# A change to a kernel

A Trainium2 kernel in raw Bass. Each change is traced through the code before it is run; then its result is given, and at the end why.

## The inputs

From the reference program:

~~~python
kernel_name = 'mk_perceiver_d1_seqx_r4_47a45c'
~~~

The reference program's inputs, by name, type and shape:

~~~text
x: float32 [16, 64, 256]
ctx_1024: float32 [16, 256, 256]
L0_xattn_Wq: float32 [256, 256]
L0_xattn_bq: float32 [256]
L0_xattn_Wk: float32 [256, 256]
L0_xattn_bk: float32 [256]
L0_xattn_Wv: float32 [256, 256]
L0_xattn_bv: float32 [256]
L0_xattn_Wo: float32 [256, 256]
L0_xattn_bo: float32 [256]
L0_attn_W_qkv: float32 [768, 256]
L0_attn_b_qkv: float32 [768]
L0_attn_W_lat: float32 [16, 16]
L0_attn_b_lat: float32 [16]
L0_attn_W_proj: float32 [256, 256]
L0_attn_b_proj: float32 [256]
L0_ffn_router_w: float32 [256, 8]
L0_ffn_router_b: float32 [8]
L0_ffn_expert_up: float32 [8, 1024, 256]
L0_ffn_expert_down: float32 [8, 256, 1024]
~~~

## The kernel

This version passes the check below. Parts that the changes do not touch are left out, as marked.

~~~python
from contextlib import ExitStack
import numpy as np
import concourse.bass as bass
from concourse import mybir
F32 = mybir.dt.float32
BF16 = mybir.dt.bfloat16
U32 = mybir.dt.uint32
ALU = mybir.AluOpType
ACT = mybir.ActivationFunctionType
AX_X = mybir.AxisListType.X
P = 128
B, L, D = 16, 64, 256
LC = 256
H = 16
HD = D // H
T = B * L // P
BT = P // L
KC = D // P
G = 4
NJ = KC * G
E, DFF = 8, 1024
FC = DFF // P
EPS = 1e-5
SCALE = HD ** -0.5
MASKED = -1e30
EVALS = 6
JD = 3
NEWTON = 24
OFF_BY = 1e-6
C3 = 3.0
SLOTS = [
    [("B", "clip0"), ("F", "stats")],
    [("B", "clip1"), ("C", "turn2"), ("F", "norm")],
    [("B", "weights0"), ("C", "attend2"), ("F", "queries")],
# ... lines 35 to 45 left out
LAG = {"F": 0, "B": 2, "C": 3}
BANKS = {
# ... lines 48 to 55 left out
FILLS = {bank: [(stage, name) for steps in SLOTS for stage, step in steps
                for name, at in BANKS.get(step, {}).items() if at == bank] for bank in range(8)}
WHERE = {name: (bank, k, stage) for bank, fills in FILLS.items() for k, (stage, name) in enumerate(fills)}
def fills_till(name, t):
    bank, k, stage = WHERE[name]
    ahead = [LAG[stage] - LAG[other] + (i <= k) for i, (other, _) in enumerate(FILLS[bank])]
    if isinstance(t, int):
        return sum(min(max(t + x, 0), T) for x in ahead)
    return len(ahead) * t + sum(ahead)
LEVELS = [2] + [7] * (EVALS - 1)
def level(it, b, k):
    return sum(2 * LEVELS[i] for i in range(it)) + b * LEVELS[it] + k + 1
PER = {"update_step": 2 * sum(LEVELS), "start_step": 2 * 8, "stats": 2, "clip": 2,
       "sum_act": 2 * EVALS, "sum_dve": 2 * EVALS, "off_step": 4}
ZEROED = 5
A0, A1, A2 = -0.0272, 1.527, 1.368
SLOPE = 24.0
def program(nc, a, out, debug=None):
    with ExitStack() as ctx:
        def sb(name, shape, dt=F32):
            return ctx.enter_context(nc.sbuf_tensor(name, shape, dt))
        sems = {}
        def sem(name):
            if name not in sems:
                sems[name] = ctx.enter_context(nc.semaphore(name))
            return sems[name]
        def due(name, t, k=1):
            return sem(name), PER.get(name, 1) * t + k
        bank = [ctx.enter_context(nc.psum_tensor(f"bank{i}", [P, 512], F32)) for i in range(8)]
        def ps(name):
            return bank[WHERE[name][0]]
        def full(name, t):
            return sem(f"bank{WHERE[name][0]}_full"), fills_till(name, t)
        def filled(name):
            return sem(f"bank{WHERE[name][0]}_full"), 1
        def emptied(name):
            return sem(f"bank{WHERE[name][0]}_free"), 1
        def read_out(name, t):
            return sem(f"bank{WHERE[name][0]}_free"), fills_till(name, t)
        def wait_free(pe, name, t):
            before = fills_till(name, t) - 1
            if not (isinstance(before, int) and before == 0):
                pe.wait_ge(sem(f"bank{WHERE[name][0]}_free"), before)
        wq = sb("wq", [P, KC, D])
        wk = sb("wk", [P, KC, D])
# ... lines 101 to 111 left out
        blatv = sb("blatv", [P, D])
        bpr = sb("bpr", [P, D])
        brr = sb("brr", [P, E])
        ident = sb("ident", [P, P])
        parity = sb("parity", [P, 2])
        wbias = sb("wbias", [P, L])
        order8 = sb("order8", [P, E])
        nhalf = sb("nhalf", [P, 1])
        phalf = sb("phalf", [P, NJ])
        zeros = sb("zeros", [P, LC])
# ... lines 122 to 128 left out
        vz = [sb(f"vz{i}", [P, 2 * BT, 2, D]) for i in range(2)]
        s_sb = [sb(f"scores{i}", [P, BT, NJ, LC]) for i in range(2)]
# ... lines 131 to 154 left out
        vz2 = sb("vz2", [L, BT, 2, D])
# ... lines 156 to 163 left out
        xn3 = sb("xn3", [P, D])
        xn3T = sb("xn3T", [P, KC, P])
        logits = sb("logits", [P, T, E])
        ex3 = sb("ex3", [P, T, E])
        probs = sb("probs", [P, T, E])
        rt_a = sb("rt_a", [P, T, E])
        rt_b = sb("rt_b", [P, T, E])
        chosen = sb("chosen", [P, 2, T, E])
        rt_r = sb("rt_r", [P, 8, T])
        x_all = sb("x_all", [P, T * D])
        xT_all = sb("xT_all", [P, KC, T * P])
        comb = sb("comb", [P, T * E])
        wup = [sb(f"wup{i}", [P, KC, DFF]) for i in range(2)]
        wdn = [sb(f"wdn{i}", [P, FC, D]) for i in range(2)]
        x_d = a["x"].rearrange("(t p) d -> t p d", p=P)
        c_d = a["ctxT"].rearrange("(c p) n -> p c n", p=P)
        out_d = out.rearrange("(t p) d -> p t d", p=P)
        up_d = a["upT"].rearrange("e (c p) f -> p c e f", p=P)
        dn_d = a["downT"].rearrange("e (c p) d -> p c e d", p=P)
        def w_d(name):
            return a[name].rearrange("(c p) n -> p c n", p=P)
        loads_q = [(wq, w_d("wq")), (bqk, a["bqk"]), (parity, a["parity"]), (ident, a["ident"]), (bor, a["bo"])]
        loads_kv = [(wk, w_d("wk")), (wv, w_d("wv")), (bvr, a["bv"])]
        loads_back = [(wo, w_d("wo")), (wqkv, w_d("wqkv")), (wproj, w_d("wproj")), (wlat, a["wlat"]),
                      (wr, w_d("wr")), (bqkv, a["bqkv"]), (blatk, a["blatk"]), (blatv, a["blatv"]),
                      (bpr, a["bproj"]), (brr, a["br"]), (wbias, a["wbias"]), (order8, a["order8"])]
        block = ctx.enter_context(nc.Block())
        def whole(x):
            return x[tuple(slice(None) for _ in x.shape)]
        def sp_front(sp, n, i):
            t = 2 * n + i
            if not (isinstance(n, int) and n == 0):
                sp.wait_ge(*due("xb", t - 2))
                sp.wait_ge(*due("xn1", t - 2))
                sp.wait_ge(*full("v1", t - 2))
            sp.dma_start(xin[i][:, :], x_d[bass.ds(t, 1), :, :].rearrange("t p d -> p (t d)")).then_inc(sem(f"x_in{i}"), 16)
            sp.dma_start(ctxT[i][:, :, :], c_d[:, :, bass.ds(t * (BT * LC), BT * LC)]).then_inc(sem(f"ctx_in{i}"), 16)
        def ln_stats(dve, n, x, t):
            dve.bn_stats(out=ln[n]["st"][:, :], in_=x).then_inc(sem(f"ln{n}_stats"), 1)
            dve.wait_ge(*due(f"ln{n}_stats", t))
            parted(dve)
            dve.bn_aggr(out=ln[n]["mv"][:, :], in_=ln[n]["st"][:, :]).then_inc(sem(f"ln{n}_mean"), 1)
        def ln_rstd(pool, n, t):
            pool.wait_ge(*due(f"ln{n}_mean", t))
            parted(pool)
            pool.tensor_scalar(ln[n]["ve"][:, :], ln[n]["mv"][:, 1:2], EPS, 1.0, ALU.add, ALU.mult).then_inc(sem(f"ln{n}_var"), 1)
            pool.wait_ge(*due(f"ln{n}_var", t))
            pool.tensor_tensor(ln[n]["rstd"][:, :], ln[n]["ve"][:, :], nhalf[:, :], op=ALU.pow).then_inc(sem(f"ln{n}_rstd"), 1)
        def ln_apply(dve, n, y, x, t, done):
            dve.wait_ge(*due(f"ln{n}_rstd", t))
            dve.tensor_scalar(y, x, ln[n]["mv"][:, 0:1], ln[n]["rstd"][:, :], ALU.subtract, ALU.mult).then_inc(sem(done), 1)
        def after_first(t):
            return not (isinstance(t, int) and t == 0)
        mm = nc.tensor.matmul
        def transposed(dst, src):
            for c in range(KC):
                last = nc.tensor.transpose(dst[:, c * P:(c + 1) * P], src[:, c * P:(c + 1) * P], ident[:, :])
            return last
        def times(dst, xT, w, width=D):
            for c in range(KC):
                last = mm(dst[:, 0:width], xT[:, c, :], w[:, c, :], start=(c == 0), stop=(c == KC - 1))
            return last
        def parted(eng):
            eng.sem_inc(sem(f"parted_{eng.engine.name}"), 1)
        def pe_front(pe, step, t, n, i):
# ... lines 229 to 232 left out
            if step == "queries":
                pe.wait_ge(*read_out("xnT", t))
                wait_free(pe, "q", t)
                for c in range(KC):
# ... lines 237 to 271 left out
        def pe_back(pe, step, t, i):
# ... lines 273 to 372 left out
                transposed(ps("x3T"), xn3).then_inc(*filled("x3T"))
            if step == "logits":
                pe.wait_ge(*read_out("x3T", t))
                wait_free(pe, "rt", t)
                times(ps("rt"), xn3T, wr, E).then_inc(*filled("rt"))
        def flat(x):
            return x.rearrange("p a b -> p (a b)")
        def flat3(x):
            return x.rearrange("p a b c -> p (a b c)")
        def act_front(act, step, t, i):
            if step == "norm":
                act.wait_ge(*full("xnT", t))
                if after_first(t):
                    act.wait_ge(*full("q", t - 1))
                act.activation(flat(xn1T[:, :, :]), ps("xnT")[:, 0:D], ACT.Copy).then_inc(*emptied("xnT"))
            if step == "keys":
                for c in range(KC):
# ... lines 390 to 394 left out
            if step.startswith("scores"):
                for m in (2 * int(step[-1]), 2 * int(step[-1]) + 1):
                    b, g = divmod(m, G)
                    act.wait_ge(*full(f"s{m}", t))
                    act.activation(flat(s_sb[i][:, b, 2 * g:2 * g + 2, :]), ps(f"s{m}")[:, :], ACT.Copy).then_inc(*emptied(f"s{m}"))
        def act_back(act, step, t, i):
            if step in ("weights0", "weights1"):
# ... lines 402 to 406 left out
            if step == "attend":
                act.wait_ge(*full("av", t))
                if after_first(t):
                    act.wait_ge(*full("wo", t - 1))
                act.activation(flat(oT[:, :, :]), ps("av")[:, 0:D], ACT.Copy).then_inc(*emptied("av"))
            if step == "norm2":
                act.wait_ge(*full("x2T", t))
                if after_first(t):
                    act.wait_ge(*full("v", t - 1))
                act.activation(flat(xn2T[:, :, :]), ps("x2T")[:, 0:D], ACT.Copy).then_inc(*emptied("x2T"))
            if step == "qkv":
                act.wait_ge(*full("v", t))
# ... lines 419 to 424 left out
            if step == "latent":
                act.wait_ge(*full("kl", t))
                if after_first(t):
                    for g in range(G):
                        act.wait_ge(*full(f"l{g}", t - 1))
                act.activation(flat(klT[:, :, :]), ps("kl")[:, 0:D], ACT.Identity, bias=blatk[:, :]).then_inc(*emptied("kl"))
            if step == "exp2":
                act.wait_ge(*due("shifted2", t))
                act.activation(flat3(e2[:, :, :, :]), flat3(e2[:, :, :, :]), ACT.Exp).then_inc(sem("exp2"), 1)
            if step == "turn2":
                for g in range(G):
                    act.wait_ge(*full(f"u{g}", t))
                    if g == 0 and after_first(t):
                        act.wait_ge(*full("av2", t - 1))
                    act.activation(flat(a2T[:, g, :, :]), ps(f"u{g}")[0:L, :], ACT.Copy).then_inc(*emptied(f"u{g}"))
            if step == "attend2":
                act.wait_ge(*full("av2", t))
                if after_first(t):
                    act.wait_ge(*full("pr", t - 1))
                act.activation(flat(o2T[:, :, :]), ps("av2")[:, 0:D], ACT.Copy).then_inc(*emptied("av2"))
            if step == "router":
                act.wait_ge(*full("x3T", t))
                if after_first(t):
                    act.wait_ge(*full("rt", t - 1))
                    act.wait_ge(*due("xT_kept", t - 1))
                act.activation(flat(xn3T[:, :, :]), ps("x3T")[:, 0:D], ACT.Copy).then_inc(*emptied("x3T"))
        def act_evals(act, it, b, t, i):
            if it == 0:
                act.wait_ge(*due("start_step", t, 8 * b + 8))
                if after_first(t):
                    act.wait_ge(*due("sum_act", t, b - 1))
            else:
                act.wait_ge(*due("update_step", t, level(it - 1, b, LEVELS[it - 1] - 1)))
            for j in range(JD, NJ):
                last = act.activation(junk[:, b, j, :], s_sb[i][:, b, j, :], ACT.Relu, bias=u_it[:, it, b, j:j + 1],
                                      accum_out=f_it[:, it, b, j:j + 1])
            last.then_inc(sem("sum_act"), 1)
        def masked_queries(dve, dst, name, bias):
            for c in range(KC):
                for par in range(2):
                    last = dve.tensor_scalar(dst[:, c, :, par, :], ps(name)[:, c * P:(c + 1) * P].rearrange("p (b q) -> p b q", b=BT),
                                             bias[:, c:c + 1], parity[:, par:par + 1], ALU.add, ALU.mult)
            return last
        def heads_of(x, par):
            return x.rearrange("p (h two d) -> p h two d", two=2, d=HD)[:, :, par, :]
# ... lines 470 to 494 left out
        def dve_back(dve, step, t, n, i):
# ... lines 496 to 505 left out
            if step == "out":
                dve.wait_ge(*full("wo", t))
                dve.wait_ge(*due("xb", t))
                dve.tensor_tensor(x1[:, :], ps("wo")[:, 0:D], xb[i][:, :], op=ALU.add).then_inc(*emptied("wo"))
                dve.wait_ge(*read_out("wo", t))
                ln_stats(dve, 1, x1[:, :], t)
            if step == "norm2":
# ... lines 513 to 527 left out
            if step == "windows":
                for g in range(G):
# ... lines 530 to 532 left out
                    dve.tensor_tensor(a2[:, g, :, :], ps(f"l{g}")[:, 0:BT * KC * L].rearrange("p (n k) -> p n k", k=L),
                                      wbias[:, :].unsqueeze(1).to_broadcast([P, BT * KC, L]), op=ALU.add).then_inc(*emptied(f"l{g}"))
                for g in range(G):
                    dve.wait_ge(*read_out(f"l{g}", t))
                dve.tensor_reduce(mx2[:, :, :], a2[:, :, :, :], axis=AX_X, op=ALU.max).then_inc(sem("max2"), 1)
            if step == "sum2":
                dve.wait_ge(*due("exp2", t))
                dve.tensor_reduce(sm2[:, :, :], e2[:, :, :, :], axis=AX_X, op=ALU.add).then_inc(sem("sum2"), 1)
                dve.wait_ge(*due("sum2", t))
                dve.reciprocal(rs2[:, :, :], sm2[:, :, :]).then_inc(sem("rsum2"), 1)
            if step == "proj":
                dve.wait_ge(*full("pr", t))
                dve.wait_ge(*due("x1b", t))
                if after_first(t):
                    dve.wait_ge(*due("x_kept", t - 1))
                dve.tensor_tensor(x2[:, :], ps("pr")[:, 0:D], x1b[:, :], op=ALU.add).then_inc(*emptied("pr"))
                dve.wait_ge(*read_out("pr", t))
                ln_stats(dve, 2, x2[:, :], t)
            if step == "norm3":
                ln_apply(dve, 2, xn3[:, :], x2[:, :], t, "xn3")
            if step == "logits":
                dve.wait_ge(*full("rt", t))
                dve.tensor_tensor(logits[:, bass.ds(t, 1), :].rearrange("p t e -> p (t e)"), ps("rt")[:, 0:E], brr[:, :], op=ALU.add).then_inc(*emptied("rt"))
        def dve_stats(dve, b, t, i):
            for g in range(G):
                dve.wait_ge(*read_out(f"s{b * G + g}", t))
            for j in range(NJ):
                last = dve.bn_stats(out=st[i][:, b, j, :], in_=s_sb[i][:, b, j, :])
            last.then_inc(sem("stats"), 1)
        def dve_eval(dve, it, b, j, t, i):
            if j == 0:
                if it == 0:
                    dve.wait_ge(*due("start_step", t, 8 * b + 8))
                    if after_first(t):
                        dve.wait_ge(*due("sum_dve", t, b - 1))
                else:
                    dve.wait_ge(*due("update_step", t, level(it - 1, b, LEVELS[it - 1] - 1)))
            ins = dve.scalar_tensor_tensor(out=junk[:, b, j, :], in0=s_sb[i][:, b, j, :], scalar=u_it[:, it, b, j:j + 1],
                                           in1=zeros[:, :], op0=ALU.add, op1=ALU.max, accum_out=f_it[:, it, b, j:j + 1])
            if j == JD - 1:
                ins.then_inc(sem("sum_dve"), 1)
# ... lines 574 to 606 left out
        def dve_general(dve, t, i):
            dve.wait_ge(*due("update_step", t, level(EVALS - 1, 1, LEVELS[-1] - 1)))
            dve.tensor_scalar(off16[:, :], f_it[:, EVALS - 1, :, :].rearrange("p b j -> p (b j)"), 1.0, 1.0, ALU.subtract, ALU.mult).then_inc(sem("off_step"), 1)
            dve.wait_ge(*due("off_step", t, 1))
            dve.tensor_tensor(off16b[:, :], off16[:, :], off16[:, :], op=ALU.mult).then_inc(sem("off_step"), 1)
            dve.wait_ge(*due("off_step", t, 2))
            dve.tensor_reduce(off[:, :], off16b[:, :], axis=AX_X, op=ALU.max).then_inc(sem("off_step"), 1)
        def dve_general_run(dve, t, i):
            dve.wait_ge(*due("off_all", t))
            dve.tensor_scalar(flag[:, :], offmax[:, :], OFF_BY, 1.0, ALU.is_gt, ALU.mult).then_inc(sem("off_step"), 1)
            dve.wait_ge(*due("off_step", t, 4))
            parted(dve)
# ... lines 619 to 646 left out
        def dve_clip(dve, b, t, i):
            for j in range(NJ):
                last = dve.tensor_scalar(s_sb[i][:, b, j, :], s_sb[i][:, b, j, :], u_it[:, EVALS, b, j:j + 1], 0.0, ALU.add, ALU.max)
            last.then_inc(sem("clip"), 1)
        def pool_start(pool, b, t, i):
            def link(k, ins):
                ins.then_inc(sem("start_step"), 1)
                pool.wait_ge(*due("start_step", t, 8 * b + k))
                parted(pool)
# ... lines 656 to 665 left out
        def pool_front(pool, step, t, n, i):
            if step == "stats":
                ln_rstd(pool, 0, t)
            if step in ("start0", "start1"):
                pool_start(pool, int(step[-1]), t, i)
            if step == "xb":
                pool.wait_ge(sem(f"x_in{i}"), n * 16 + 16)
                if not (isinstance(n, int) and n == 0):
                    pool.wait_ge(*read_out("wo", t - 2))
                pool.tensor_tensor(xb[i][:, :], xin[i][:, :], bor[:, :], op=ALU.add).then_inc(sem("xb"), 1)
        def pool_back(pool, step, t, n, i):
            if step == "out":
                ln_rstd(pool, 1, t)
                pool.tensor_tensor(x1b[:, :], x1[:, :], bpr[:, :], op=ALU.add).then_inc(sem("x1b"), 1)
            if step == "windows":
                pool.wait_ge(*due("max2", t))
# ... lines 682 to 684 left out
            if step == "sum2":
                pool.wait_ge(*due("rsum2", t))
                pool.tensor_tensor(a2[:, :, :, :].rearrange("p g n k -> p (g n) k"), e2[:, :, :, :].rearrange("p g n k -> p (g n) k"),
                                   rs2[:, :, :].rearrange("p g n -> p (g n)").unsqueeze(2).to_broadcast([P, G * BT * KC, L]),
                                   op=ALU.mult).then_inc(sem("weights2"), 1)
            if step == "proj":
                ln_rstd(pool, 2, t)
                pool.tensor_copy(x_all[:, bass.ds(t * D, D)], x2[:, :]).then_inc(sem("x_kept"), 1)
            if step == "router":
                pool.wait_ge(*read_out("x3T", t))
                pool.tensor_copy(xT_all[:, :, bass.ds(t * P, P)], xn3T[:, :, :]).then_inc(sem("xT_kept"), 1)
        def pool_off(pool, t):
            pool.wait_ge(*due("off_step", t, 3))
            parted(pool)
            pool.partition_all_reduce(offmax[:, :], off[:, :], P, bass.bass_isa.ReduceOp.max).then_inc(sem("off_all"), 1)
        def side_steps(slot, front, back, close):
            tiles = {"F": front, "B": back, "C": close}
            return [(stage, step, tiles[stage]) for stage, step in SLOTS[slot] if tiles[stage]]
        def pe_pass(pe, front, main, back, close):
            for slot in range(len(SLOTS)):
                for stage, step, (n, i) in side_steps(slot, front, back, close):
                    if stage == "F":
                        pe_front(pe, step, 2 * n + i, n, i)
                    else:
                        pe_back(pe, step, 2 * n + i, i)
        def act_pass(act, front, main, back, close):
            for slot in range(len(SLOTS)):
                if main and slot < 2 * EVALS:
                    act_evals(act, slot // 2, slot % 2, 2 * main[0] + main[1], main[1])
                for stage, step, (n, i) in side_steps(slot, front, back, close):
                    if stage == "F":
                        act_front(act, step, 2 * n + i, i)
                    else:
                        act_back(act, step, 2 * n + i, i)
# ... lines 719 to 740 left out
        def pool_pass(pool, front, main, back, close):
            for slot in range(len(SLOTS)):
                if main and slot == 2 * EVALS:
                    pool_off(pool, 2 * main[0] + main[1])
                for stage, step, (n, i) in side_steps(slot, front, back, close):
                    if stage == "F":
                        pool_front(pool, step, 2 * n + i, n, i)
                    else:
                        pool_back(pool, step, 2 * n + i, n, i)
        def passes(eng, one_pass):
            one_pass(eng, (0, 0), None, None, None)
            one_pass(eng, (0, 1), (0, 0), None, None)
            eng.wait_ge(sem("w_back"), 16 * len(loads_back))
            one_pass(eng, (1, 0), (0, 1), (0, 0), None)
            one_pass(eng, (1, 1), (1, 0), (0, 1), (0, 0))
            with eng.Fori(2, T // 2) as n:
                one_pass(eng, (n, 0), (n - 1, 1), (n - 1, 0), (n - 2, 1))
                one_pass(eng, (n, 1), (n, 0), (n - 1, 1), (n - 1, 0))
            last = T // 2 - 1
            one_pass(eng, None, (last, 1), (last, 0), (last - 1, 1))
            one_pass(eng, None, None, (last, 1), (last, 0))
            one_pass(eng, None, None, None, (last, 1))
        def dve_route(dve):
            step = [0]
            def link(ins):
                ins.then_inc(sem("route_step"), 1)
                step[0] += 1
                dve.wait_ge(sem("route_step"), step[0])
            def per_tile(k):
                return rt_r[:, k, :]
            def spread(k):
                return rt_r[:, k, :].unsqueeze(2).to_broadcast([P, T, E])
            order = order8[:, :].unsqueeze(1).to_broadcast([P, T, E])
            dve.wait_ge(*read_out("rt", T - 1))
            link(dve.tensor_reduce(per_tile(0), logits[:, :, :], axis=AX_X, op=ALU.max))
            dve.tensor_tensor(rt_a[:, :, :], logits[:, :, :], spread(0), op=ALU.subtract).then_inc(sem("logits_shifted"), 1)
            dve.wait_ge(sem("router_exp"), 1)
            link(dve.tensor_reduce(per_tile(1), ex3[:, :, :], axis=AX_X, op=ALU.add))
            link(dve.reciprocal(per_tile(2), per_tile(1)))
            link(dve.tensor_tensor(probs[:, :, :], ex3[:, :, :], spread(2), op=ALU.mult))
            left = probs
            for k in range(2):
                link(dve.tensor_reduce(per_tile(3 + 2 * k), left[:, :, :], axis=AX_X, op=ALU.max))
                link(dve.tensor_tensor(rt_b[:, :, :], left[:, :, :], spread(3 + 2 * k), op=ALU.is_equal))
                link(dve.tensor_tensor(ex3[:, :, :], rt_b[:, :, :], order, op=ALU.mult))
                link(dve.tensor_reduce(per_tile(4 + 2 * k), ex3[:, :, :], axis=AX_X, op=ALU.max))
                link(dve.tensor_tensor(chosen[:, k, :, :], order, spread(4 + 2 * k), op=ALU.is_equal))
                if k == 0:
                    link(dve.scalar_tensor_tensor(out=rt_a[:, :, :], in0=chosen[:, 0, :, :], scalar=-2.0, in1=probs[:, :, :],
                                                  op0=ALU.mult, op1=ALU.add))
                    left = rt_a
            link(dve.tensor_tensor(rt_b[:, :, :], chosen[:, 0, :, :], chosen[:, 1, :, :], op=ALU.add))
            link(dve.tensor_tensor(comb[:, :].rearrange("p (t e) -> p t e", t=T), rt_b[:, :, :], probs[:, :, :], op=ALU.mult))
        HT = T // 2
        hT = [s_sb[i][:, :, :, :].rearrange("p b j k -> p (b j k)").rearrange("p (f n) -> p f n", f=FC) for i in range(2)]
        def expert_loop(eng, half_up, half_down):
            def two(r, first):
                for i in range(2):
                    for h in range(2):
                        half_up(eng, r, i, h)
                        if h == 1:
                            half_down(eng, r, i, 0)
                        elif i == 1:
                            half_down(eng, r, 0, 1)
                        elif not first:
                            half_down(eng, r - 1, 1, 1)
            two(0, True)
            with eng.Fori(1, E // 2) as r:
                two(r, False)
            half_down(eng, E // 2 - 1, 1, 1)
        def pe_up(pe, r, i, h):
            q = 4 * r + (2 * i + h)
            first = isinstance(r, int) and i == 0 and h == 0
            if h == 0:
                pe.wait_ge(sem(f"w_exp{i}"), r * 32 + 32)
            for f in range(FC):
                if not (first and f < 4):
                    pe.wait_ge(sem("hidden"), q * FC + (f - 3))
                for kk in range(KC):
                    last = mm(bank[f % 4][:, :], wup[i][:, kk, f * P:(f + 1) * P], xT_all[:, kk, h * 512:(h + 1) * 512],
                              start=(kk == 0), stop=(kk == KC - 1))
                last.then_inc(sem("up"), 1)
        def pe_down(pe, r, i, h):
            q = 4 * r + (2 * i + h)
            pe.wait_ge(sem("hidden"), q * FC + FC)
            for m in range(HT):
                if not (isinstance(q, int) and q == 0):
                    pe.wait_ge(sem("acc_done"), q * HT + (m - HT + 1))
                for f in range(FC):
                    last = mm(bank[4 + m][:, 0:D], hT[h][:, f, m * P:(m + 1) * P], wdn[i][:, f, :],
                              start=(f == 0), stop=(f == FC - 1))
                last.then_inc(sem("down"), 1)
        def act_up(act, r, i, h):
            q = 4 * r + (2 * i + h)
            if not (isinstance(q, int) and q < 2):
                act.wait_ge(sem("down"), q * HT - HT)
            for f in range(FC):
                act.wait_ge(sem("up"), q * FC + (f + 1))
                act.activation(hT[h][:, f, :], bank[f % 4][:, :], ACT.Gelu).then_inc(sem("hidden"), 1)
        def dve_down(dve, r, i, h):
            q = 4 * r + (2 * i + h)
            for m in range(HT):
                tile = h * HT + m
                acc = x_all[:, tile * D:(tile + 1) * D]
                if not (isinstance(q, int) and q < 2):
                    dve.wait_ge(sem("acc_done"), q * HT + (m + 1 - 2 * HT))
                dve.wait_ge(sem("down"), q * HT + (m + 1))
                w = comb[:, bass.ds(r * 2 + (i + tile * E), 1)]
                dve.scalar_tensor_tensor(out=acc, in0=bank[4 + m][:, 0:D], scalar=w, in1=acc, op0=ALU.mult, op1=ALU.add)\
                   .then_inc(sem("acc_done"), 1)
        def sp_experts(sp):
            with sp.Fori(1, E // 2) as r:
                for i in range(2):
                    sp.wait_ge(sem("down"), r * (4 * HT) + (2 * HT * i - 2 * HT))
                    sp.dma_start(wup[i][:, :, :], up_d[:, :, bass.ds(r * 2 + i, 1), :].rearrange("p c e f -> p c (e f)")).then_inc(sem(f"w_exp{i}"), 16)
                    sp.dma_start(wdn[i][:, :, :], dn_d[:, :, bass.ds(r * 2 + i, 1), :].rearrange("p c e d -> p c (e d)")).then_inc(sem(f"w_exp{i}"), 16)
            sp.wait_ge(sem("acc_done"), E * T)
            sp.dma_start(out_d, x_all[:, :].rearrange("p (t d) -> p t d", t=T)).then_inc(sem("out"), 16)
            sp.wait_ge(sem("out"), 16)
        def weights_arrived(eng):
            eng.wait_ge(sem("w_q"), 16 * len(loads_q))
            eng.wait_ge(sem("w_kv"), 16 * len(loads_kv))
        @block.sync
        def _(sp):
            sp_front(sp, 0, 0)
            for dst, src in loads_q:
                sp.dma_start(whole(dst), src).then_inc(sem("w_q"), 16)
            for dst, src in loads_kv:
                sp.dma_start(whole(dst), src).then_inc(sem("w_kv"), 16)
            sp_front(sp, 0, 1)
            for dst, src in loads_back:
                sp.dma_start(whole(dst), src).then_inc(sem("w_back"), 16)
            for e in range(2):
                sp.dma_start(wup[e][:, :, :], up_d[:, :, e, :]).then_inc(sem(f"w_exp{e}"), 16)
                sp.dma_start(wdn[e][:, :, :], dn_d[:, :, e, :]).then_inc(sem(f"w_exp{e}"), 16)
            with sp.Fori(1, T // 2) as n:
                for i in range(2):
                    sp_front(sp, n, i)
            sp_experts(sp)
        @block.tensor
        def _(pe):
            weights_arrived(pe)
            passes(pe, pe_pass)
            pe.wait_ge(*due("xT_kept", T - 1))
            expert_loop(pe, pe_up, pe_down)
        @block.scalar
        def _(act):
            weights_arrived(act)
            passes(act, act_pass)
            act.wait_ge(sem("logits_shifted"), 1)
            act.activation(flat(ex3[:, :, :]), flat(rt_a[:, :, :]), ACT.Exp).then_inc(sem("router_exp"), 1)
            expert_loop(act, act_up, lambda *_: None)
        @block.vector
        def _(dve):
            dve.memset(zeros[:, :], 0.0).then_inc(sem("zeros"), 1)
            weights_arrived(dve)
            dve.wait_ge(sem("zeros"), 1)
            dve.wait_ge(sem("zeroed"), ZEROED)
            passes(dve, dve_pass)
            dve.wait_ge(*due("x_kept", T - 1))
            dve_route(dve)
            expert_loop(dve, lambda *_: None, dve_down)
        @block.gpsimd
        def _(pool):
            for dst, value in ((nhalf, -0.5), (phalf, 0.5), (vz[0], 0.0), (vz[1], 0.0), (vz2, 0.0)):
                pool.memset(whole(dst), value).then_inc(sem("zeroed"), 1)
            pool.wait_ge(sem("zeroed"), ZEROED)
            weights_arrived(pool)
            passes(pool, pool_pass)
INPUTS = ["x", "ctxT", "wq", "wk", "wv", "wo", "wqkv", "wproj", "wlat", "wr", "bqk", "bqkv", "blatk",
          "bv", "bo", "blatv", "bproj", "br", "ident", "parity", "wbias", "order8", "upT", "downT"]
def layouts(i):
    def c(x):
        return np.ascontiguousarray(x)
    def column(b):
        return c(b.reshape(-1, P).T)
    def rows(b):
        return c(np.broadcast_to(b.reshape(1, -1), (P, b.size)))
    heads = P // HD
    wlat = np.zeros((heads, HD, heads, HD), np.float32)
    for h in range(heads):
        wlat[h, :, h, :] = i["L0_attn_W_lat"].T
    p = np.arange(P)
    parity = np.where((p[:, None] // HD) % 2 == np.arange(2)[None, :], SCALE, 0.0).astype(np.float32)
    count = np.zeros((L, L))
    for q in range(L):
        win = list(range(max(0, q - 3), min(L, q + 4)))
        win += [L - 1 if q < 3 else 0] * (7 - len(win))
        for k in win:
            count[q, k] += 1
    wbias = np.full((L, L), MASKED, np.float32)
    wbias[count > 0] = np.log(count[count > 0])
    return {
        "x": i["x"].reshape(B * L, D), "ctxT": c(i["ctx_1024"].reshape(B * LC, D).T),
        "wq": i["L0_xattn_Wq"], "wk": i["L0_xattn_Wk"], "wv": i["L0_xattn_Wv"], "wo": i["L0_xattn_Wo"],
        "wqkv": c(i["L0_attn_W_qkv"].T), "wproj": c(i["L0_attn_W_proj"].T), "wlat": wlat.reshape(P, P),
        "wr": i["L0_ffn_router_w"],
        "bqk": column(np.concatenate([i["L0_xattn_bq"], i["L0_xattn_bk"]])), "bqkv": column(i["L0_attn_b_qkv"]),
        "blatk": c(np.tile(i["L0_attn_b_lat"], heads).reshape(P, 1)),
        "bv": rows(i["L0_xattn_bv"]), "bo": rows(i["L0_xattn_bo"]), "blatv": rows(np.tile(i["L0_attn_b_lat"], H)),
        "bproj": rows(i["L0_attn_b_proj"]), "br": rows(i["L0_ffn_router_b"]),
        "ident": np.eye(P, dtype=np.float32), "parity": parity, "wbias": c(np.tile(wbias, (2, 1))),
        "order8": np.tile(np.arange(E, 0, -1, dtype=np.float32), (P, 1)),
        "upT": c(i["L0_ffn_expert_up"].transpose(0, 2, 1)), "downT": c(i["L0_ffn_expert_down"].transpose(0, 2, 1)),
    }
def kernel(**inputs):
    import concourse.bacc as bacc
    from concourse.bass_utils import run_bass_kernel_spmd
    arrays = layouts({k: np.asarray(v) for k, v in inputs.items()})
    nc = bacc.Bacc("TRN2", target_bir_lowering=False, num_devices=1)
    aps = {n: nc.dram_tensor(f"in_{n}", arrays[n].shape, F32, kind="ExternalInput").ap() for n in INPUTS}
    out = nc.dram_tensor("out", (B * L, D), F32, kind="ExternalOutput").ap()
    program(nc, aps, out)
    got = run_bass_kernel_spmd(nc, [{f"in_{n}": arrays[n] for n in INPUTS}], core_ids=[0])
    return got.results[0]["out"].reshape(B, L, D)
~~~

## The check

Each version is built for the chip and then run in the instruction-level simulator with its race detector on. The run must end, and the outputs must be finite and agree with the reference within bounds. A version can fail by a data race, a semaphore race, a deadlock, NaN or inf, wrong values, a read of memory that it has not written, or a refusal by the build. The simulator fills memory that was never written with NaN and refuses most reads of bytes that still belong to an earlier tile.

## Change 1, to the kernel above

~~~diff
--- before.py
+++ after.py
@@ -25,6 +25,7 @@
 MASKED = -1e30
 EVALS = 6
 JD = 3
+MAX_BLOCKS = 2 * B * L // P + E - 1
 NEWTON = 24
 OFF_BY = 1e-6
 C3 = 3.0
@@ -67,7 +68,8 @@
     return sum(2 * LEVELS[i] for i in range(it)) + b * LEVELS[it] + k + 1
 PER = {"update_step": 2 * sum(LEVELS), "start_step": 2 * 8, "stats": 2, "clip": 2,
        "sum_act": 2 * EVALS, "sum_dve": 2 * EVALS, "off_step": 4}
-ZEROED = 5
+ZEROED = 6
+SELECTED = 16
 A0, A1, A2 = -0.0272, 1.527, 1.368
 SLOPE = 24.0
 def program(nc, a, out, debug=None):
@@ -171,12 +173,30 @@
         chosen = sb("chosen", [P, 2, T, E])
         rt_r = sb("rt_r", [P, 8, T])
         x_all = sb("x_all", [P, T * D])
-        xT_all = sb("xT_all", [P, KC, T * P])
-        comb = sb("comb", [P, T * E])
+        x3_all = sb("x3_all", [P, T, D])
+        selected = sb("selected", [P, T * E])
+        earlier = sb("earlier", [P, P])
+        ones = sb("ones", [P, P])
+        steps = sb("steps", [P, T - 1])
+        before8 = sb("before8", [P, E, E])
+        count = sb("count", [P, 6, E])
+        over = sb("over", [P, E, T - 1])
+        summed = sb("summed", [P, E, E])
+        blocks = sb("blocks", [P, 2 * E], U32)
+        slot_f = sb("slot_f", [P, 2, T])
+        slot = sb("slot", [P, 2, T], U32)
+        xe = sb("xe", [P, D])
+        xeT = sb("xeT", [P, KC, P])
+        ye = sb("ye", [P, D])
+        reach = MAX_BLOCKS + T - 1
+        lists = nc.dram_tensor("lists", ((reach + 2) * P, D), F32).ap()
+        results = nc.dram_tensor("results", (reach * P, D), F32).ap()
         wup = [sb(f"wup{i}", [P, KC, DFF]) for i in range(2)]
         wdn = [sb(f"wdn{i}", [P, FC, D]) for i in range(2)]
         x_d = a["x"].rearrange("(t p) d -> t p d", p=P)
         c_d = a["ctxT"].rearrange("(c p) n -> p c n", p=P)
+        lists_d = lists.rearrange("(n p) d -> n p d", p=P)
+        results_d = results.rearrange("(n p) d -> n p d", p=P)
         out_d = out.rearrange("(t p) d -> p t d", p=P)
         up_d = a["upT"].rearrange("e (c p) f -> p c e f", p=P)
         dn_d = a["downT"].rearrange("e (c p) d -> p c e d", p=P)
@@ -186,7 +206,8 @@
         loads_kv = [(wk, w_d("wk")), (wv, w_d("wv")), (bvr, a["bv"])]
         loads_back = [(wo, w_d("wo")), (wqkv, w_d("wqkv")), (wproj, w_d("wproj")), (wlat, a["wlat"]),
                       (wr, w_d("wr")), (bqkv, a["bqkv"]), (blatk, a["blatk"]), (blatv, a["blatv"]),
-                      (bpr, a["bproj"]), (brr, a["br"]), (wbias, a["wbias"]), (order8, a["order8"])]
+                      (bpr, a["bproj"]), (brr, a["br"]), (wbias, a["wbias"]), (order8, a["order8"]),
+                      (earlier, a["earlier"]), (steps, a["steps"]), (before8, a["before8"])]
         block = ctx.enter_context(nc.Block())
         def whole(x):
             return x[tuple(slice(None) for _ in x.shape)]
@@ -446,7 +467,6 @@
                 act.wait_ge(*full("x3T", t))
                 if after_first(t):
                     act.wait_ge(*full("rt", t - 1))
-                    act.wait_ge(*due("xT_kept", t - 1))
                 act.activation(flat(xn3T[:, :, :]), ps("x3T")[:, 0:D], ACT.Copy).then_inc(*emptied("x3T"))
         def act_evals(act, it, b, t, i):
             if it == 0:
@@ -549,6 +569,9 @@
                 dve.wait_ge(*read_out("pr", t))
                 ln_stats(dve, 2, x2[:, :], t)
             if step == "norm3":
+                if after_first(t):
+                    dve.wait_ge(*full("x3T", t - 1))
+                    dve.wait_ge(*due("x3_kept", t - 1))
                 ln_apply(dve, 2, xn3[:, :], x2[:, :], t, "xn3")
             if step == "logits":
                 dve.wait_ge(*full("rt", t))
@@ -691,8 +714,8 @@
                 ln_rstd(pool, 2, t)
                 pool.tensor_copy(x_all[:, bass.ds(t * D, D)], x2[:, :]).then_inc(sem("x_kept"), 1)
             if step == "router":
-                pool.wait_ge(*read_out("x3T", t))
-                pool.tensor_copy(xT_all[:, :, bass.ds(t * P, P)], xn3T[:, :, :]).then_inc(sem("xT_kept"), 1)
+                pool.wait_ge(*due("xn3", t))
+                pool.tensor_copy(x3_all[:, bass.ds(t, 1), :].rearrange("p t d -> p (t d)"), xn3[:, :]).then_inc(sem("x3_kept"), 1)
         def pool_off(pool, t):
             pool.wait_ge(*due("off_step", t, 3))
             parted(pool)
@@ -789,74 +812,136 @@
                     link(dve.scalar_tensor_tensor(out=rt_a[:, :, :], in0=chosen[:, 0, :, :], scalar=-2.0, in1=probs[:, :, :],
                                                   op0=ALU.mult, op1=ALU.add))
                     left = rt_a
-            link(dve.tensor_tensor(rt_b[:, :, :], chosen[:, 0, :, :], chosen[:, 1, :, :], op=ALU.add))
-            link(dve.tensor_tensor(comb[:, :].rearrange("p (t e) -> p t e", t=T), rt_b[:, :, :], probs[:, :, :], op=ALU.mult))
-        HT = T // 2
-        hT = [s_sb[i][:, :, :, :].rearrange("p b j k -> p (b j k)").rearrange("p (f n) -> p f n", f=FC) for i in range(2)]
-        def expert_loop(eng, half_up, half_down):
-            def two(r, first):
+            link(dve.tensor_tensor(selected[:, :].rearrange("p (t e) -> p t e", t=T), chosen[:, 0, :, :], chosen[:, 1, :, :], op=ALU.add))
+            dve.wait_ge(sem("ranked"), 1)
+            link(dve.tensor_reduce(count[:, 0, :], bank[1][:, 0:T * E].rearrange("p (t e) -> p e t", t=T), axis=AX_X, op=ALU.add))
+            link(dve.tensor_tensor(over[:, :, :], count[:, 0, :].unsqueeze(2).to_broadcast([P, E, T - 1]),
+                                   steps[:, :].unsqueeze(1).to_broadcast([P, E, T - 1]), op=ALU.is_gt))
+            link(dve.tensor_reduce(count[:, 1, :], over[:, :, :], axis=AX_X, op=ALU.add))
+            link(dve.tensor_scalar(count[:, 2, :], count[:, 1, :], 1.0, 1.0, ALU.add, ALU.mult))
+            link(dve.tensor_tensor(summed[:, :, :], count[:, 2, :].unsqueeze(1).to_broadcast([P, E, E]), before8[:, :, :], op=ALU.mult))
+            link(dve.tensor_reduce(count[:, 3, :], summed[:, :, :], axis=AX_X, op=ALU.add))
+            link(dve.tensor_scalar(count[:, 4, :], count[:, 3, :], float(P), 1.0, ALU.mult, ALU.mult))
+            link(dve.tensor_tensor(rt_b[:, :, :], bank[0][:, 0:T * E].rearrange("p (t e) -> p t e", t=T),
+                                   count[:, 4, :].unsqueeze(1).to_broadcast([P, T, E]), op=ALU.add))
+            for k in range(2):
+                link(dve.tensor_tensor(ex3[:, :, :], chosen[:, k, :, :], rt_b[:, :, :], op=ALU.mult))
+                link(dve.tensor_reduce(slot_f[:, k, :], ex3[:, :, :], axis=AX_X, op=ALU.add))
+                dve.tensor_copy(slot[:, k, :], slot_f[:, k, :]).then_inc(sem("slots"), 1)
+            dve.tensor_copy(blocks[:, 0:E], count[:, 2, :]).then_inc(sem("blocks"), 1)
+            dve.tensor_copy(blocks[:, E:2 * E], count[:, 3, :]).then_inc(sem("blocks"), 1)
+        hT = s_sb[0][:, 0, :, :].rearrange("p j k -> p (j k)")[:, 0:FC * P].rearrange("p (f n) -> p f n", f=FC)
+        gathered = s_sb[1]
+        SEEDS = {"result_ready": 1, "result_stored": 16}
+        def expert_loop(eng, each_block, at_expert=None, after_expert=None):
+            eng.wait_ge(sem("blocks"), 2)
+            def expert(r, i):
+                if at_expert:
+                    at_expert(eng, r, i)
+                n = eng.value_load(blocks[0:1, bass.ds(r * 2 + i, 1)], min_val=1, max_val=T)
+                first = eng.value_load(blocks[0:1, bass.ds(r * 2 + (E + i), 1)], min_val=0, max_val=MAX_BLOCKS - 1)
+                with eng.Fori(0, n) as j:
+                    each_block(eng, first + j, i)
+            with eng.Fori(0, E // 2 - 1) as r:
                 for i in range(2):
-                    for h in range(2):
-                        half_up(eng, r, i, h)
-                        if h == 1:
-                            half_down(eng, r, i, 0)
-                        elif i == 1:
-                            half_down(eng, r, 0, 1)
-                        elif not first:
-                            half_down(eng, r - 1, 1, 1)
-            two(0, True)
-            with eng.Fori(1, E // 2) as r:
-                two(r, False)
-            half_down(eng, E // 2 - 1, 1, 1)
-        def pe_up(pe, r, i, h):
-            q = 4 * r + (2 * i + h)
-            first = isinstance(r, int) and i == 0 and h == 0
-            if h == 0:
-                pe.wait_ge(sem(f"w_exp{i}"), r * 32 + 32)
+                    expert(r, i)
+                    if after_expert:
+                        after_expert(eng, r * 2 + (i + 2), i)
+            for i in range(2):
+                expert(E // 2 - 1, i)
+        def pe_turn():
+            return transposed(bank[3], xe)
+        def pe_expert_weights(pe, r, i):
+            pe.wait_ge(sem(f"w_exp{i}"), r * 32 + 32)
+            parted(pe)
+        def pe_block(pe, g, i):
+            pe.wait_ge(sem("rows_turned"), g + 1)
             for f in range(FC):
-                if not (first and f < 4):
-                    pe.wait_ge(sem("hidden"), q * FC + (f - 3))
                 for kk in range(KC):
-                    last = mm(bank[f % 4][:, :], wup[i][:, kk, f * P:(f + 1) * P], xT_all[:, kk, h * 512:(h + 1) * 512],
+                    last = mm(bank[f // 4][:, (f % 4) * P:(f % 4 + 1) * P], wup[i][:, kk, f * P:(f + 1) * P], xeT[:, kk, :],
                               start=(kk == 0), stop=(kk == KC - 1))
-                last.then_inc(sem("up"), 1)
-        def pe_down(pe, r, i, h):
-            q = 4 * r + (2 * i + h)
-            pe.wait_ge(sem("hidden"), q * FC + FC)
-            for m in range(HT):
-                if not (isinstance(q, int) and q == 0):
-                    pe.wait_ge(sem("acc_done"), q * HT + (m - HT + 1))
-                for f in range(FC):
-                    last = mm(bank[4 + m][:, 0:D], hT[h][:, f, m * P:(m + 1) * P], wdn[i][:, f, :],
-                              start=(f == 0), stop=(f == FC - 1))
-                last.then_inc(sem("down"), 1)
-        def act_up(act, r, i, h):
-            q = 4 * r + (2 * i + h)
-            if not (isinstance(q, int) and q < 2):
-                act.wait_ge(sem("down"), q * HT - HT)
+                if f % 4 == 3:
+                    last.then_inc(sem("up"), 1)
+            pe.wait_ge(sem("rows_in"), g * 16 + 32)
+            pe_turn().then_inc(sem("turned"), 1)
+            pe.wait_ge(sem("result_ready"), g + SEEDS["result_ready"])
             for f in range(FC):
-                act.wait_ge(sem("up"), q * FC + (f + 1))
-                act.activation(hT[h][:, f, :], bank[f % 4][:, :], ACT.Gelu).then_inc(sem("hidden"), 1)
-        def dve_down(dve, r, i, h):
-            q = 4 * r + (2 * i + h)
-            for m in range(HT):
-                tile = h * HT + m
-                acc = x_all[:, tile * D:(tile + 1) * D]
-                if not (isinstance(q, int) and q < 2):
-                    dve.wait_ge(sem("acc_done"), q * HT + (m + 1 - 2 * HT))
-                dve.wait_ge(sem("down"), q * HT + (m + 1))
-                w = comb[:, bass.ds(r * 2 + (i + tile * E), 1)]
-                dve.scalar_tensor_tensor(out=acc, in0=bank[4 + m][:, 0:D], scalar=w, in1=acc, op0=ALU.mult, op1=ALU.add)\
-                   .then_inc(sem("acc_done"), 1)
+                if f % 4 == 0:
+                    pe.wait_ge(sem("hidden"), g * 2 + (f // 4 + 1))
+                last = mm(bank[2][:, 0:D], hT[:, f, :], wdn[i][:, f, :], start=(f == 0), stop=(f == FC - 1))
+            last.then_inc(sem("down"), 1)
+        def act_block(act, g, i):
+            for h in range(2):
+                act.wait_ge(sem("up"), g * 2 + (h + 1))
+                act.activation(flat(hT[:, 4 * h:4 * h + 4, :]), bank[h][:, :], ACT.Gelu).then_inc(sem("hidden"), 1)
+        def dve_turned(dve, g):
+            dve.wait_ge(sem("turned"), g + 1)
+            dve.tensor_copy(flat(xeT[:, :, :]), bank[3][:, 0:D]).then_inc(sem("rows_turned"), 1)
+        def dve_block(dve, g, i):
+            dve_turned(dve, g + 1)
+            dve.wait_ge(sem("down"), g + 1)
+            dve.wait_ge(sem("result_stored"), g * 16 + SEEDS["result_stored"])
+            dve.tensor_copy(ye[:, :], bank[2][:, 0:D]).then_inc(sem("result_ready"), 1)
+        def sp_rows(sp, g):
+            sp.dma_start(xe[:, :], lists_d[bass.ds(g, 1), :, :].rearrange("t p d -> p (t d)")).then_inc(sem("rows_in"), 16)
+        def sp_block(sp, g, i):
+            sp.wait_ge(sem("turned"), g + 2)
+            sp_rows(sp, g + 2)
+            sp.wait_ge(sem("result_ready"), g + (1 + SEEDS["result_ready"]))
+            sp.dma_start(results_d[bass.ds(g, 1), :, :].rearrange("t p d -> p (t d)"), ye[:, :]).then_inc(sem("result_stored"), 16)
+        def weights_of(sp, e, i):
+            sp.dma_start(wup[i][:, :, :], up_d[:, :, bass.ds(e, 1), :].rearrange("p c e f -> p c (e f)")).then_inc(sem(f"w_exp{i}"), 16)
+            sp.dma_start(wdn[i][:, :, :], dn_d[:, :, bass.ds(e, 1), :].rearrange("p c e d -> p c (e d)")).then_inc(sem(f"w_exp{i}"), 16)
         def sp_experts(sp):
-            with sp.Fori(1, E // 2) as r:
-                for i in range(2):
-                    sp.wait_ge(sem("down"), r * (4 * HT) + (2 * HT * i - 2 * HT))
-                    sp.dma_start(wup[i][:, :, :], up_d[:, :, bass.ds(r * 2 + i, 1), :].rearrange("p c e f -> p c (e f)")).then_inc(sem(f"w_exp{i}"), 16)
-                    sp.dma_start(wdn[i][:, :, :], dn_d[:, :, bass.ds(r * 2 + i, 1), :].rearrange("p c e d -> p c (e d)")).then_inc(sem(f"w_exp{i}"), 16)
-            sp.wait_ge(sem("acc_done"), E * T)
-            sp.dma_start(out_d, x_all[:, :].rearrange("p (t d) -> p t d", t=T)).then_inc(sem("out"), 16)
-            sp.wait_ge(sem("out"), 16)
+            sp.wait_ge(sem("scattered"), 16 * 2 * T)
+            sp_rows(sp, 0)
+            sp.wait_ge(sem("turned"), 1)
+            sp_rows(sp, 1)
+            expert_loop(sp, sp_block, after_expert=weights_of)
+            total = sp.value_load(blocks[0:1, E - 1:E], min_val=1, max_val=T) + \
+                sp.value_load(blocks[0:1, 2 * E - 1:2 * E], min_val=0, max_val=MAX_BLOCKS - 1)
+            sp.wait_ge(sem("result_stored"), total * 16 + SEEDS["result_stored"])
+            sp.wait_ge(sem("rows_in"), total * 16 + 32)
+            sp.sem_inc(sem("results_stored"), 1)
+            for t in range(T):
+                sp.wait_ge(sem(f"added{t}"), 2)
+                sp.dma_start(out_d[:, t, :], x_all[:, t * D:(t + 1) * D]).then_inc(sem("out"), 16)
+            sp.wait_ge(sem("out"), 16 * T)
+        def pe_rank(pe):
+            for i in range(4):
+                pe.wait_ge(sem(f"bank{i}_free"), len(FILLS[i]) * T)
+            pe.wait_ge(sem("route_step"), SELECTED)
+            for s in range(T):
+                mm(bank[0][:, s * E:T * E], ones[:, :] if s else earlier[:, :], selected[:, 0:(T - s) * E],
+                   start=(s == 0), stop=(s == T - 1))
+            mm(bank[1][:, 0:T * E], ones[:, :], selected[:, :], start=True, stop=True).then_inc(sem("ranked"), 1)
+        def pool_scatter(pool):
+            pool.wait_ge(sem("lists_zeroed"), 16)
+            for k in range(2):
+                pool.wait_ge(sem("slots"), k + 1)
+                for t in range(T):
+                    pool.indirect_dma_start(out=lists, out_offset=bass.IndirectOffsetOnAxis(ap=slot[:, k, t:t + 1], axis=0),
+                                            in_=x3_all[:, t, :], in_offset=None).then_inc(sem("scattered"), 16)
+        def pool_gather(pool):
+            pool.wait_ge(sem("results_stored"), 1)
+            for t in range(T):
+                for k in range(2):
+                    pool.indirect_dma_start(out=gathered[:, k, t, :], out_offset=None, in_=results,
+                                            in_offset=bass.IndirectOffsetOnAxis(ap=slot[:, k, t:t + 1], axis=0)).then_inc(sem(f"gathered{t}"), 16)
+        def dve_combine(dve):
+            def add(t, k):
+                acc = x_all[:, t * D:(t + 1) * D]
+                if k == 0:
+                    dve.wait_ge(sem(f"gathered{t}"), 32)
+                else:
+                    dve.wait_ge(sem(f"added{t}"), 1)
+                dve.scalar_tensor_tensor(out=acc, in0=gathered[:, k, t, :], scalar=rt_r[:, 3 + 2 * k, t:t + 1], in1=acc,
+                                         op0=ALU.mult, op1=ALU.add).then_inc(sem(f"added{t}"), 1)
+            for t in range(T + 1):
+                if t < T:
+                    add(t, 0)
+                if t:
+                    add(t - 1, 1)
         def weights_arrived(eng):
             eng.wait_ge(sem("w_q"), 16 * len(loads_q))
             eng.wait_ge(sem("w_kv"), 16 * len(loads_kv))
@@ -876,20 +961,25 @@
             with sp.Fori(1, T // 2) as n:
                 for i in range(2):
                     sp_front(sp, n, i)
+            sp.wait_ge(sem("zeros"), 1)
+            sp.dma_start(lists.rearrange("(n p) d -> p n d", p=P)[:, 0:MAX_BLOCKS + 2, :],
+                         zeros[:, :].unsqueeze(1).to_broadcast([P, MAX_BLOCKS + 2, D])).then_inc(sem("lists_zeroed"), 16)
             sp_experts(sp)
         @block.tensor
         def _(pe):
             weights_arrived(pe)
             passes(pe, pe_pass)
-            pe.wait_ge(*due("xT_kept", T - 1))
-            expert_loop(pe, pe_up, pe_down)
+            pe_rank(pe)
+            pe.wait_ge(sem("rows_in"), 16)
+            pe_turn().then_inc(sem("turned"), 1)
+            expert_loop(pe, pe_block, at_expert=pe_expert_weights)
         @block.scalar
         def _(act):
             weights_arrived(act)
             passes(act, act_pass)
             act.wait_ge(sem("logits_shifted"), 1)
             act.activation(flat(ex3[:, :, :]), flat(rt_a[:, :, :]), ACT.Exp).then_inc(sem("router_exp"), 1)
-            expert_loop(act, act_up, lambda *_: None)
+            expert_loop(act, act_block)
         @block.vector
         def _(dve):
             dve.memset(zeros[:, :], 0.0).then_inc(sem("zeros"), 1)
@@ -899,16 +989,22 @@
             passes(dve, dve_pass)
             dve.wait_ge(*due("x_kept", T - 1))
             dve_route(dve)
-            expert_loop(dve, lambda *_: None, dve_down)
+            dve.sem_inc(sem("result_ready"), SEEDS["result_ready"])
+            dve.sem_inc(sem("result_stored"), SEEDS["result_stored"])
+            dve_turned(dve, 0)
+            expert_loop(dve, dve_block)
+            dve_combine(dve)
         @block.gpsimd
         def _(pool):
-            for dst, value in ((nhalf, -0.5), (phalf, 0.5), (vz[0], 0.0), (vz[1], 0.0), (vz2, 0.0)):
+            for dst, value in ((nhalf, -0.5), (phalf, 0.5), (vz[0], 0.0), (vz[1], 0.0), (vz2, 0.0), (ones, 1.0)):
                 pool.memset(whole(dst), value).then_inc(sem("zeroed"), 1)
             pool.wait_ge(sem("zeroed"), ZEROED)
             weights_arrived(pool)
             passes(pool, pool_pass)
+            pool_scatter(pool)
+            pool_gather(pool)
 INPUTS = ["x", "ctxT", "wq", "wk", "wv", "wo", "wqkv", "wproj", "wlat", "wr", "bqk", "bqkv", "blatk",
-          "bv", "bo", "blatv", "bproj", "br", "ident", "parity", "wbias", "order8", "upT", "downT"]
+          "bv", "bo", "blatv", "bproj", "br", "ident", "parity", "wbias", "order8", "earlier", "steps", "before8", "upT", "downT"]
 def layouts(i):
     def c(x):
         return np.ascontiguousarray(x)
@@ -941,6 +1037,9 @@
         "bproj": rows(i["L0_attn_b_proj"]), "br": rows(i["L0_ffn_router_b"]),
         "ident": np.eye(P, dtype=np.float32), "parity": parity, "wbias": c(np.tile(wbias, (2, 1))),
         "order8": np.tile(np.arange(E, 0, -1, dtype=np.float32), (P, 1)),
+        "earlier": np.triu(np.ones((P, P), np.float32), 1),
+        "steps": np.tile(P * np.arange(1, T, dtype=np.float32), (P, 1)),
+        "before8": c(np.broadcast_to(np.tril(np.ones((E, E), np.float32), -1), (P, E, E))),
         "upT": c(i["L0_ffn_expert_up"].transpose(0, 2, 1)), "downT": c(i["L0_ffn_expert_down"].transpose(0, 2, 1)),
     }
 def kernel(**inputs):
~~~

### Trace

1. The diff, in order.
 - Constants: `MAX_BLOCKS`, `ZEROED` 5 to 6, `SELECTED = 16`.
 - Buffers: `xT_all` and `comb` go. `x3_all`, `selected`, `earlier`, `ones`, `steps`, `before8`, `count`, `over`, `summed`, `blocks`, `slot_f`, `slot`, `xe`, `xeT`, `ye` and DRAM `lists`, `results` come.
 - `loads_back` gains three loads.
 - ACT `router` loses its `xT_kept` wait. DVE `norm3` gains waits on `x3T` and `x3_kept`. Pool `router` copies `xn3` into `x3_all`.
 - `dve_route` computes counts, block starts and slots from banks 0 and 1.
 - The expert loop works per block: banks 0 and 1 up, bank 2 down, bank 3 turn, with `rows_in`, `turned`, `rows_turned`, `up`, `hidden`, `down`, `result_ready`, `result_stored`.
 - New rank, scatter, gather and combine. The engine blocks call these; the `xT_kept` wait before the expert loop goes.

2. Constants. MAX_BLOCKS = 2*16*64/128 + 7 = 23. Block totals: eight experts sharing 2048 rows give at most floor((2048 + 8*127)/128) = 23; one empty expert gives 1 + 22 = 23. ZEROED = 6 matches six memsets. `loads_back` is waited by its own length. `route_step` counts: 1, then 3 for sum, reciprocal and probs, giving 4; the k=0 trip adds 6, giving 10; k=1 adds 5, giving 15; `selected` makes 16. SELECTED agrees.

3. Rank. `pe_rank` waits for all fills of banks 0 to 3 to be freed, then `route_step` 16. `ones` comes from Pool; DVE waits `zeroed` 6 before its passes, and PE follows DVE through `route_step`. `earlier` is covered by `w_back`. `triu(…, 1)` as lhsT sums rows p < m. Shift s=0 writes columns 0:64 with start, s=7 writes 56:64 from `selected[:, 0:8]`; this yields rows earlier in the tile plus all earlier tiles. Bank 1 holds tile totals. `ranked` sits on the last matmul, and matmuls complete in order. Values are right.

4. Slots. A count of 1024 exceeds all seven steps 128..896, giving 8 blocks; a count of 0 gives 1. `before8` is lower triangular, so starts are sums of earlier experts. The slot is rank + 128*start, unique over both choices since the two experts differ. In `dve_route` each DVE result that a later DVE instruction there reads goes through `link`; each has at most one PSUM operand. The copies to U32 count `slots` 1, 2 and `blocks` 1, 2.

5. Bounds. `first + j` is at most 22 + 7 = 29 < reach 30, and g+2 is at most 31 < 32 blocks of `lists`. Real reads reach total+1 <= 24, and blocks 0..24 are zeroed from `zeros` (LC = D = 256). Could a gather read unwritten rows of `results`? Slots stay below 128*total, and all those blocks are stored before `results_stored`.

6. Expert loop, g=0. SP loads block 0 (`rows_in` 16), PE turns it (`turned` 1), SP loads block 1 (32), DVE copies bank 3 (`rows_turned` 1). PE runs up: `up` 1 and 2. Each column group of a bank finishes before the next start clears bits. PE waits `rows_in` 32, turns block 1 (`turned` 2), waits `result_ready` 1 (the seed), waits `hidden` 1 and 2, and gives `down` 1. DVE waits `turned` 2, so the up matmuls have finished reading `xeT`; it copies, waits `down` 1 and `result_stored` 16 (the seed), writes `ye`, and `result_ready` becomes 2. SP waits `turned` 2, loads block 2, waits `result_ready` 2, stores.

7. At g=1, PE needs `result_ready` 2, so bank 2 was read; DVE needs `result_stored` 32, so `ye` was stored. PE's `hidden` waits protect banks 0 and 1 for the next trip. The last block total-1 ends with `rows_in` = 16*(total+2), exactly what SP waits for. No deadlock, and no two transfers share an ambiguous threshold here.

8. Weights. Expert r,i waits 32*r + 32; four pairs per buffer give 128 for r=3. `weights_of` is issued after `result_ready` for the expert's last block, which follows its `down`. Overwriting is ordered.

9. Aliases. `hT` takes 1024 of the 2048 elements of `s_sb[0][:, 0]`; `gathered[:, k, t, :]` fits `s_sb[1]`. Both follow the final attention reads through the bank waits. Combine: `gathered{t}` 32 is two full transfers, `added{t}` orders the two adds, and `rt_r` 3 and 5 hold the two probabilities. SP waits `added{t}` 2.

10. `xn3` reuse. DVE waits for PE's transpose and Pool's copy of t-1 before rewriting. Pool waits `xn3` of t before reading. No cycle follows.

11. Who completes `x3_all` before the scatter? The writer is `pool.tensor_copy(x3_all…, xn3[:, :]).then_inc(sem("x3_kept"), 1)`. The only wait is DVE `due("x3_kept", t - 1)` in `norm3`. For t=1..7 it asks for 1..7, covering copies 0..6. Copy 7 raises the count to 8, and no line waits for 8. The old PE wait on `xT_kept` for T-1 is deleted without a counterpart.

12. Could another chain cover copy 7? `pool_scatter` waits `lists_zeroed`, raised after `zeros`, and `slots`, raised by DVE after `read_out("rt", T - 1)`, `x_kept` T and `ranked`. The router logits come from PE's transpose of `xn3` and ACT's `xn3T`; neither passes through `x3_all`. `x_kept` sits on another Pool copy, into `x_all`. Nothing here depends on completion of copy 7.

13. Does Pool program order close it? The scatter `in_=x3_all[:, t, :]` is a DMA issued from GpSimd. The Trainium skill's GPSIMD page says completion gates only what waits on the semaphore, and the next Pool instruction may start while other cores still write. Cores 0 and 1 generate descriptors and the DMA engines read all 128 partitions, so queue order is no completion edge. For t=7 the copy's write and the scatter's read are unordered. The delay through routing makes stale data unlikely in time, yet it adds no ordering edge.

14. Weighing. Arithmetic, seeds, loop counts and bounds close. The one open pair is Pool's copy of tile 7 into `x3_all` against the scatter DMA that reads it, on every schedule missing an edge. Forecast: the race detector reports a data race on `x3_all`. What remains uncertain is whether it credits Pool order towards a software-generated DMA.

Verdict before the run: it fails with a data race (chance of passing: 32 in 100).

### Result

The version failed with a data race.

~~~text
RaceCondition: Single-core race (core 0)
READ(x3_all) without proper synchronization with prior op WRITE(x3_all) which is Pool instruction #259, but this READ is only synchronized with Pool instructions through #258. The current op is SDMA packets on SWDGE queue 0 (qPoolDynamic) engines 0,1,2,3,4,5,6,7,8,9,10,11,12,13,14,15 (#7 on engine 0).
Prior Instruction I-8226 :  PL TensorCopy wait:S[xn3]>=8 out=[dt.float32@x3_all_set+1792:[[2048, 128], [1, 256]]] in=[dt.float32@xn3_set:[[256, 128], [1, 256]]]  update:S[x3_kept]++1
Current Instruction I-8252 :  PL DMACopy out=[dt.float32@lists_set:[[256, 4096], [1, 256]]] in=[dt.float32@x3_all_set+1792:[[2048, 128], [1, 256]], dt.uint32@slot_set+7:[[16, 128], [1, 1]], R[Pool_last_index_8250]] queue=qPoolDynamic mode=Copy oob_is_err=True cce_op=AluOpType.bypass single_packet=False ant_dge_precooked=False  update:S[scattered]+=16
~~~

## Trying a fix

Steps 11 to 13 found this fault. I-8226, Pool instruction #259, writes tile 7 at x3_all+1792 and raises `x3_kept`; I-8252, the SWDGE scatter reading those bytes, is ordered only through #258. A wait for eight `x3_kept` increments is missing before the scatter.

~~~diff
--- before.py
+++ after.py
@@ -917,4 +917,5 @@
             mm(bank[1][:, 0:T * E], ones[:, :], selected[:, :], start=True, stop=True).then_inc(sem("ranked"), 1)
         def pool_scatter(pool):
+            pool.wait_ge(*due("x3_kept", T - 1))
             pool.wait_ge(sem("lists_zeroed"), 16)
             for k in range(2):
~~~

`due("x3_kept", T - 1)` asks for 8, exactly the number of copies, so every scatter follows the last write. The copies precede the wait on Pool and need nothing from the scatter, so no deadlock arises. What remains is a fault hidden behind the scatter, in the dynamic block loop, the gather or the combine; their counts close in the trace, and the seven earlier scatters were accepted. Chance of passing: 85 in 100.

The patched version passed the check.

The run confirms that the added wait for 8 closes the race and that no second fault stops the check; the patched version was not run on a chip. It cures the fault, since the first scatter now follows the completion of every copy into `x3_all`. It gives up only an overlap of tile 7's copy with the scatters of tiles 0 to 6.

## Why change 1 failed

The rule that decides the case agrees with the Trainium skill's GPSIMD page: a DMA issued from Pool that reads SBUF needs a wait, direct or through another engine, or an explicit drain, that covers the completion of the Pool instruction that wrote those bytes, and queue order does not supply it.

Before the change the last tile was protected by PE's wait on `due("xT_kept", T - 1)` ahead of the expert loop, and no DMA read the kept copy.

For a chip, the skill page lets cores 0 and 1 go on to the next Pool instruction while other cores still write. Routing work and seven earlier scatters probably give the copy time to land, so actual stale rows are unsettled (not run).

The trace in hindsight. The forecast before the first run was right. Steps 11, 12 and 13 decided it, and they hold: the waits stop one copy short, no other chain covers that copy, and Pool queue order does not close the gap.

The doubt left in step 14, whether the checker "credits Pool order towards a software-generated DMA", is settled: it does not, and the patched version passes with one semaphore wait added.

Step 9's claim about the last attention reads rests partly on left-out lines of `BANKS`, `pe_back` and `dve_back`. Step 13's "unlikely in time" is an estimate, not run.

To carry over. When a change makes a Pool-issued DMA read a buffer that Pool copies fill tile by tile, check that some wait, direct or through another engine, or an explicit drain covers the completion of the last copy. Waits of the form `t - 1` inside the loop do not by themselves cover tile T - 1, and Pool queue order does not replace the wait.
